# A change to a kernel

A Trainium2 kernel in raw Bass. Each change is traced through the code before it is run; then its result is given, and at the end why.

## The inputs

From the reference program:

~~~python
kernel_name = 'mk_vit_tower_d1_tok_img256_2c0ea5'
~~~

The reference program's inputs, by name, type and shape:

~~~text
x: float32 [4, 64, 512, 64]
L0_tok_W: float32 [256, 1152]
L0_attn_W_qkv: float32 [256, 768]
L0_attn_b_qkv: float32 [768]
L0_attn_W_out: float32 [256, 256]
L0_attn_b_out: float32 [256]
L0_ffn_router_w: float32 [8, 256]
L0_ffn_w1: float32 [8, 256, 256]
L0_ffn_b1: float32 [8, 256]
L0_ffn_w2: float32 [8, 256, 256]
L0_ffn_b2: float32 [8, 256]
~~~

## The kernel

This version passes the check below. Parts that the changes do not touch are left out, as marked.

~~~python
from contextlib import ExitStack
import concourse.bass as bass
from concourse import mybir
F32 = mybir.dt.float32
F32R = mybir.dt.float32r
F16 = mybir.dt.float16
I32 = mybir.dt.int32
U32 = mybir.dt.uint32
ALU = mybir.AluOpType
ACT = mybir.ActivationFunctionType
AX = mybir.AxisListType
ds = bass.ds
P = 128
B, C, T, V = 4, 64, 512, 64
D = 256
E = 8
PATCH, STRIDE = 16, 8
NPATCH = T // STRIDE
NT = V * NPATCH
TILES = NT // P
ALL = B * TILES
CHUNK_TILES = 4
CHUNKS = TILES // CHUNK_TILES
CT = CHUNK_TILES * P
KC = C * PATCH // P
ROWS = CT // V * STRIDE // 2 + STRIDE // 2
XC = ROWS * V
XQ = XC // 4
DC = D // P
FREQ = [(0, f) for f in range(PATCH // 2 + 1)] + [(1, f) for f in range(1, PATCH // 2)]
KW = len(FREQ) * C // P
WS = 64.0
KS = 256.0
EPS_LN, EPS_DIV, EPS_NORM = 1e-5, 1e-7, 1e-12
BLOCK = 256
NBLOCKS = 2 * (B * NT // BLOCK + E - 1)
LIST_BLOCKS = B * NT // BLOCK
CAP = B * NT + BLOCK
LISTS = 2 * E
XR = 2 * D + 4
RING = 12
TR = 6
LEAD = TILES + 8
HA = 8
STEPS = ALL + LEAD + 13
SETS = [(0, NBLOCKS // 2), (NBLOCKS // 2, NBLOCKS // 2)]
LATE_COUNT = STEPS - 4
YR = 6
SETUP_LOADS = 16
UC = 3
assert sum(n for _, n in SETS) == NBLOCKS and (SETS[0][1] - E + 1) * BLOCK >= B * NT and YR == 2 * UC
assert LATE_COUNT == ALL + LEAD + 9
def build(nc, a, out):
    ctx = ExitStack()
    with ctx:
        def sb(name, shape, dt, of=ctx):
            return of.enter_context(nc.sbuf_tensor(name, shape, dt))
        def sem(name):
            return ctx.enter_context(nc.semaphore(name))
        xs_rows = [nc.dram_tensor(f"xs_rows{x}", (E * CAP, XR // 2), F32, kind="Internal").ap() for x in range(2)]
        h_rows = nc.dram_tensor("h_rows", (B * NT, D), F32, kind="Internal").ap()
# ... lines 62 to 80 left out
        pick = sb("pick", [P, 2], F32)
        eps_ln = sb("eps_ln", [P, 1], F32)
        iota_e = sb("iota_e", [P, E], F32)
        region0 = sb("region0", [P, LISTS], F32)
# ... lines 85 to 95 left out
        st2 = sb("st2", [P, 4, 6], F32)
        mv2 = sb("mv2", [P, 4, 2], F32)
        sd2 = sb("sd2", [P, 4], F32)
        rstd2 = sb("rstd2", [P, 4], F32)
        norm_by2 = sb("norm_by2", [P, 2, 4], F32)
# ... lines 101 to 105 left out
        r_q = sb("r_q", [P, 4], F32)
# ... lines 107 to 112 left out
        before = sb("before", [P, LISTS], F16)
# ... lines 114 to 186 left out
        def tail(rows, x, dt=F32):
            return rows[:, :, 2 * D:XR].bitcast(dt)[:, :, x]
        def turned(x, d, t, n=1):
            at = t % LEAD * P
            return xnT[:, x, d, at:at + n * P]
        bank = [ctx.enter_context(nc.psum_tensor(f"bank{n}", [P, 512], F32)) for n in range(8)]
        def half(n, s):
            return bank[n][:, D * s:D * s + D]
# ... lines 195 to 219 left out
        p2_made, p1_made, q_rooted = sem("p2_made"), sem("p1_made"), sem("q_rooted")
        p2_used, p1_used, r_q_made = sem("p2_used"), sem("p1_used"), sem("r_q_made")
        var2_made, sd2_made, rstd2_made, h_added = sem("var2_made"), sem("sd2_made"), sem("rstd2_made"), sem("h_added")
        xn2_made, xn2_hi_made, xn2_lo_made = sem("xn2_made"), sem("xn2_hi_made"), sem("xn2_lo_made")
        rows_stored = [sem(f"rows_stored{n}") for n in range(RING)]
# ... lines 225 to 240 left out
        def all_meet(eng, k):
            settled(eng)
            eng.drain().then_inc(phase_end, 1)
            eng.wait_ge(phase_end, 5 * k)
            settled(eng)
        def settled(eng):
            eng.sem_inc(waited, 1)
        def three(eng, o, hi, lo, w_hi, w_lo, first, last, free=False):
            eng.matmul(o, hi, w_hi, start=first, stop=False, skip_group_check=free)
            eng.matmul(o, lo, w_hi, start=False, stop=False, skip_group_check=free)
            return eng.matmul(o, hi, w_lo, start=False, stop=last, skip_group_check=free)
        def before_last(i):
            return 32 * ((i - UC) // UC)
        SLOTS = range(NBLOCKS + 3)
        def second(n):
            return n >= SETS[1][0]
        def pieces_at(s):
            return [j for j in (2 * s, 2 * s + 1) if 0 <= j < 10]
        def chain_at(s):
            b, k = divmod(s - TILES, TILES)
            return (b, k) if s >= TILES and b < B else (None, None)
        ALONE = LEAD - 4
        def turn_at(t):
            return half(7 if t < ALONE else 1, 0)
        LAST = (B - 1) * TILES
        LAST_TURN = LAST - 6
        def p2_at(u):
            return half(2 if u >= LAST and u % 2 else 6, 0)
        def p1_at(u):
            return half(3 if u >= LAST and u % 2 else 7, 0)
        def turn_2_at(t):
            return half(1 if t >= LAST_TURN else 6, 0).bitcast(F16)
        def p_free(u):
            return u - 1 if u >= LAST + 2 else u
        def row_tile(t):
            return slice(t * P, t * P + P)
        block = ctx.enter_context(nc.Block())
        @block.sync
        def _(sp):
            def load(o, i):
                sp.dma_start(o, i).then_inc(loaded, 16)
# ... lines 282 to 301 left out
            def load_x(c, q):
                sp.wait_ge(x_hi_done, 4 * (c - 1) + q + 1)
                sp.wait_ge(x_lo_done, 4 * (c - 1) + q + 1)
                sp.dma_start(x_raw[:, q, :], a["x"][c][:, q * XQ:(q + 1) * XQ]).then_inc(x_in[q], 16)
            def spill(t):
                sp.wait_ge(h_kept, t + 1)
                sp.dma_start(h_rows[row_tile(t), :], h_a[:, t % HA, :]).then_inc(h_spilled[t % HA], 16)
            def load_h(t):
                sp.wait_ge(h_spilled[t % HA], 16 * (t // HA) + 16)
                if t >= RING:
                    sp.wait_ge(out_stored[t % RING], 16 * (t // RING))
                sp.dma_start(h_b[:, t % RING, :], h_rows[row_tile(t), :]).then_inc(h_in[t % RING], 16)
            def store_base(t):
                sp.wait_ge(h_added, t + 1)
                sp.dma_start(out[row_tile(t), :], h_b[:, t % RING, :]).then_inc(out_stored[t % RING], 16)
# ... lines 317 to 333 left out
            def tiles_landed(ring, each, first, last):
                for t in range(first, last):
                    sp.wait_ge(ring[t % RING], each * (t // RING + 1))
            def store_pads(slot):
                sp.wait_ge(pads_made, 1)
                for l in range(slot * E, slot * E + E):
                    at = sp.value_load(pad_u[0:1, l:l + 1], min_val=0, max_val=E * CAP - BLOCK)
                    sp.dma_start(xs_rows[slot][ds(at, BLOCK), :].rearrange("(h p) d -> p h d", p=P), nothing).then_inc(pads_stored, 16)
                sp.dma_start(xs_rows[slot][E * CAP - BLOCK:E * CAP, :]
                             .rearrange("(h p) d -> p h d", p=P), nothing).then_inc(pads_stored, 16)
# ... lines 344 to 359 left out
            def slot(n):
                if n == 0:
                    load_block(0)
                    load_block(1)
                if n + 2 < NBLOCKS:
                    load_block(n + 2)
                if n == 0:
                    store_pads(1)
            for q in range(4):
                load_x(1, q)
            for s in range(STEPS):
                u = s - LEAD
                if 0 <= s - 1 < ALL:
                    spill(s - 1)
                if 1 <= s and s + 7 < ALL:
                    load_x((s + 7) // 4, (s + 7) % 4)
                if 0 <= u + 3 < ALL:
# ... lines 377 to 387 left out
        def _(pe):
# ... lines 389 to 422 left out
            def keys(t):
                ahead = t + 2 if ALONE <= t + 1 < ALL else t + 1
                pe.wait_ge(xnT_hi_made, ahead)
                pe.wait_ge(xnT_lo_made, ahead)
                if t >= 1:
                    pe.wait_ge(k2_made, t)
                o = half(1, 1)
                for d in range(DC):
                    three(pe, o, turned(0, d, t), turned(1, d, t), w_k[:, 0, d, :], w_k[:, 1, d, :], d == 0, False)
                pe.matmul(o, first2[:, :], row_k[:, :], start=False, stop=True).then_inc(k_made, 1)
            def add_kx(t):
                pe.wait_ge(k2_hi_made, t + 1)
                pe.wait_ge(k2_lo_made, t + 1)
                if t % TILES == 0 and t > 0:
                    pe.wait_ge(kx_kept, t // TILES)
                for c in range(DC):
# ... lines 439 to 442 left out
            def queries(G):
                if G >= 1:
                    pe.wait_ge(q_rooted, G)
                if G >= 4:
                    pe.wait_ge(ranks_read, G - 3)
                for f in range(DC):
                    for d in range(DC):
                        w_hi, w_lo = [w_q[:, x, d, f * P:f * P + P] for x in range(2)]
                        mm = three(pe, bank[4 + f][:, :], w_hi, w_lo, turned(0, d, 4 * G, 4), turned(1, d, 4 * G, 4),
                                   d == 0, d == 1)
                mm.then_inc(q_made, 1)
# ... lines 454 to 488 left out
            def turn_2(t):
                pe.wait_ge(xn2_lo_made, t + 1)
                if t < LAST_TURN:
                    pe.wait_ge(p2_used, t + 6)
                else:
                    pe.wait_ge(k2_made, ALL)
                    pe.wait_ge(xn2T_made, t)
                o = turn_2_at(t)
                for x in range(4):
                    mm = pe.transpose(o[:, x * P:x * P + P], xrow[:, t % RING, x * P:x * P + P], ident16[:, :])
                mm.then_inc(xn2_turned, 1)
            def embed(g):
                s, par = g % 4, g // 4 % 2
                if s == 0:
                    pe.wait_ge(x_hi_done, g + 4)
                    pe.wait_ge(x_lo_done, g + 4)
                if g >= 1:
                    pe.wait_ge(h_kept, g)
                b, k = chain_at(g)
                if k == 7:
                    pe.wait_ge(kxT_kept, b + 1)
                if k == 8 or g == TILES + 8:
                    pe.wait_ge(m_ready, b + 1)
                o = half(0, 0)
                for k in range(KC):
                    at = k % 4 * XQ + (2 * s + k // 4) * V
                    hi, lo = x_hi[:, par, at:at + P], x_lo[:, par, at:at + P]
                    mm = three(pe, o, hi, lo, w_tok[:, 0, k, :], w_tok[:, 1, k, :], k == 0, k == KC - 1)
                    if k == KC // 2 - 1 and g >= LEAD + 6:
                        turn_2(g - LEAD - 6)
                mm.then_inc(h_made, 1)
            def route(G):
                pe.wait_ge(xn2T_made, 4 * G + 4)
                if G + 3 < ALL // 4:
                    pe.wait_ge(q2_made, G + 4)
                if G >= 1:
                    pe.wait_ge(ranks_read, G)
                for t in range(4 * G, 4 * G + 4):
                    o = logits_at[:, E * (t % 4):E * (t % 4) + E]
                    for d in range(DC):
                        hi, lo = [xn2T[:, t % TR, (2 * x + d) * P:(2 * x + d) * P + P] for x in range(2)]
                        mm = three(pe, o, hi, lo, w_r[:, 0, d, :], w_r[:, 1, d, :], d == 0, d == 1)
                mm.then_inc(logits_made, 1)
# ... lines 532 to 542 left out
            def turn_kx(b):
                pe.wait_ge(kx_kept, b + 1)
                pe.wait_ge(h_kept, min(b * TILES + TILES + 7, ALL))
                for c in range(DC):
                    for d in range(DC):
                        mm = pe.transpose(bank[0][:, d * D + c * P:d * D + c * P + P], kxs[:, c, d * P:d * P + P], ident[:, :])
                mm.then_inc(kx_turned, 1)
                pe.wait_ge(k4_added, (b + 1) * TILES)
                pe.wait_ge(q2_made, b * CHUNKS + 1)
                for c in range(DC):
                    mm = pe.matmul(norms_at[:, 2 * c:2 * c + 2], k4acc[:, b % 2, c * P:c * P + P], ones32[:, :],
                                   start=True, stop=True)
                mm.then_inc(norms_made, 1)
# ... lines 556 to 561 left out
                                       start=d == 0, stop=d == 1)
                mm.then_inc(m_summed, 1)
            def count(o, chunks):
                pe.wait_ge(before_made, chunks)
                pe.matmul(o[:, 0:LISTS], ones16[:, :], before[:, :], start=True, stop=True).then_inc(counts_made, 1)
            def turn_block(n):
                if n == 0:
                    pe.wait_ge(m_ready, B)
                if n >= 1:
                    pe.wait_ge(xT_made, n)
                pe.wait_ge(xg_in[n % UC], 16 * (n // UC) + 16)
                o = bank[0][:, :].bitcast(F16)
                for hh in range(2):
                    for x in range(4):
                        mm = pe.transpose(o[:, x * BLOCK + hh * P:x * BLOCK + hh * P + P],
                                          xg[n % UC][:, hh, x * P:x * P + P], ident16[:, :])
                mm.then_inc(xg_turned, 1)
            def expert(n):
                return pe.value_load(blk_e[0:1, n:n + 1], min_val=0, max_val=E - 1)
            def up(n, e):
                if n == 0:
                    pe.wait_ge(w_lo_made, 10)
                    pe.wait_ge(xn2T_made, ALL)
                    pe.wait_ge(p2_used, ALL)
                    pe.wait_ge(p1_used, ALL)
                pe.wait_ge(xT_made, n + 1)
                if n >= 2:
                    pe.wait_ge(gelu_made, n - 1)
                for f in range(DC):
                    for d in range(DC):
                        w_hi, w_lo = [w_1[:, x, ds(e, 1), d, f * P:f * P + P].rearrange("p o n -> p (o n)")
                                      for x in range(2)]
                        mm = three(pe, half(1 + n % 2, f), w_hi, w_lo, xT[n % UC][:, d, :], xT[n % UC][:, 2 + d, :],
                                   d == 0, d == 1)
                mm.then_inc(up_made, 1)
            def down(n, e):
                pe.wait_ge(g_split, n + 1)
                if n >= 1:
                    pe.wait_ge(y_made, n)
                for hh in range(2):
                    o = half(3, hh)
                    for f in range(DC):
                        hi, lo = [x[n % UC][:, f * BLOCK + hh * P:f * BLOCK + hh * P + P] for x in (g_hi, g_lo)]
                        w_hi, w_lo = [w_2[:, x, ds(e, 1), f, :].rearrange("p o n -> p (o n)") for x in range(2)]
                        three(pe, o, hi, lo, w_hi, w_lo, f == 0, False)
                    mm = pe.matmul(o, first2[:, :], row_2[:, ds(e, 1), :].rearrange("p o n -> p (o n)"),
                                   start=False, stop=True)
                mm.then_inc(down_made, 1)
            expert_of = {}
            def slot(n):
                if n < NBLOCKS:
                    turn_block(n)
                if 0 <= n - 1 < NBLOCKS:
                    expert_of[n - 1] = expert(n - 1)
                    up(n - 1, expert_of[n - 1])
                if 0 <= n - 2 < NBLOCKS:
                    down(n - 2, expert_of[n - 2])
            for s in range(STEPS):
                u = s - LEAD
                if s < ALL:
                    embed(s)
                if s >= ALL and u - 6 < LAST_TURN:
                    turn_2(u - 6)
                if 0 <= s - 4 < ALL:
                    turn(s - 4)
                if 0 <= s - 6 < ALL:
                    add_kx(s - 6)
                if 0 <= u < ALL:
                    product_1(u)
                    product_2(u)
                if LAST_TURN <= u - 6 < ALL:
                    turn_2(u - 6)
                if 0 <= s - 5 < ALL:
                    keys(s - 5)
                if s % 4 == 0 and 0 <= u + 4 < ALL:
                    queries((u + 4) // 4)
                if s % 4 == 2 and 0 <= u - 10 < ALL:
                    route((u - 10) // 4)
                b, k = chain_at(s)
                if k == 6:
                    turn_kx(b)
                if k == 7:
                    sum_m(b)
                if s % 4 == 3 and 0 <= u + 1 < ALL:
                    sum_norms((u + 1) // 4)
                if s % 4 == 3 and 0 <= u - 11 < ALL:
                    ranks((u - 11) // 4)
                if s == LATE_COUNT:
                    pe.wait_ge(p1_used, ALL)
                    count(bank[7], ALL // 4)
            for n in SLOTS:
                slot(n)
            all_meet(pe, 2)
        @block.scalar
        def _(act):
            def w_tok_high(j):
                act.wait_ge(w_made, j + 1)
                for k in (2 * j, 2 * j + 1):
                    ins = act.activation(w_tok[:, 0, k, :], half(j, k % 2), ACT.Copy)
                ins.then_inc(w_kept, 1)
            w_tok_high(0)
            w_tok_high(1)
            for q in range(4):
                act.wait_ge(x_in[q], 16)
                act.activation(x_hi[:, 0, q * XQ:(q + 1) * XQ], x_raw[:, q, :], ACT.Copy).then_inc(x_hi_done, 1)
            w_tok_high(2)
            w_tok_high(3)
            act.wait_ge(w_made, KC // 2 + 2)
            act.activation(w_vo32[:], bank[4][:, :].rearrange("p (c n) -> p c n", c=DC), ACT.Copy)
            act.activation(bvo[:], half(5, 0), ACT.Copy).then_inc(w_kept, 1)
            all_meet(act, 1)
            def normalise(t):
                act.wait_ge(rstd_made, t // 4 + 1)
                if t >= 2:
                    act.wait_ge(xn_turned, t - 1)
                    act.wait_ge(xn_lo_made, t - 1)
                if t >= 4:
                    act.wait_ge(kx_added, t - 3)
                settled(act)
                act.activation(xn32[:, t % 2, :], h_a[:, t % HA, :], ACT.Identity, scale=rstd[:, t % 4:t % 4 + 1],
                               bias=norm_by[:, 1, t % 4:t % 4 + 1]).then_inc(xn_made, 1)
                act.wait_ge(xn_made, t + 1)
                act.activation(xn_hi[:, t % 4, 0:D], xn32[:, t % 2, :], ACT.Copy).then_inc(xn_hi_made, 1)
            def keys_high(t):
                act.wait_ge(k_scaled, t + 1)
                if t >= 2:
                    act.wait_ge(kx_added, t - 1)
                act.activation(k2_hi[:, t % 2, :], k2[:, t % 2, :], ACT.Copy, scale=k_scale[:, t % 2:t % 2 + 1])\
                   .then_inc(k2_hi_made, 1)
            def fourth_keys(t):
                if t >= 2:
                    act.wait_ge(k4_added, t - 1)
                act.activation(k4[:, t % 2, :], k2[:, t % 2, :], ACT.Square, scale=k_scale[:, t % 2:t % 2 + 1])\
                   .then_inc(k4_made, 1)
            def x_high(c, q):
                act.wait_ge(x_in[q], 16 * c + 16)
                if c >= 2:
                    act.wait_ge(h_made, 4 * (c - 1))
                act.activation(x_hi[:, c % 2, q * XQ:(q + 1) * XQ], x_raw[:, q, :], ACT.Copy).then_inc(x_hi_done, 1)
            def keep_h(g):
                act.wait_ge(h_made, g + 1)
                if g >= HA:
                    act.wait_ge(h_spilled[g % HA], 16 * (g // HA))
                act.activation(h_a[:, g % HA, :], half(0, 0), ACT.Copy).then_inc(h_kept, 1)
            def xnT_high(t):
                act.wait_ge(xn_turned, t + 1)
                if t >= LEAD:
                    act.wait_ge(p1_made, t - LEAD + 1)
                at = t % LEAD * P
                act.activation(xnT[:, 0, :, at:at + P], turn_at(t).rearrange("p (c t) -> p c t", c=DC), ACT.Copy)\
                   .then_inc(xnT_hi_made, 1)
            def square_keys(t):
                act.wait_ge(k_made, t + 1)
                if t >= 2:
                    act.wait_ge(k2_lo_made, t - 1)
                act.activation(k2[:, t % 2, :], half(1, 1), ACT.Square, scale=1.0 / WS, accum_out=k2s[:, t % 2:t % 2 + 1])\
                   .then_inc(k2_made, 1)
            def squares(G):
# ... lines 720 to 722 left out
                for f in range(DC):
                    ins = act.activation(q2[:, G % 2, f, :], bank[4 + f][:, :], ACT.Square, scale=1.0 / WS,
                                         bias=col_q[:, f:f + 1])
                ins.then_inc(q2_made, 1)
            def fourth_powers(G):
                act.wait_ge(q2_made, G + 1)
                if G >= 1:
                    act.wait_ge(q4_summed, G)
                if G % CHUNKS == 1:
                    act.wait_ge(m_ready, G // CHUNKS + 1)
                act.activation(q4[:].rearrange("p c t -> p (c t)"), q2[:, G % 2].rearrange("p c t -> p (c t)"), ACT.Square)\
                   .then_inc(q4_made, 1)
            def q4_high(G):
                act.wait_ge(q4_summed, G + 1)
                if G >= 1:
                    act.wait_ge(s4_made, G)
                act.activation(q4_hi[:], q4s[:], ACT.Copy).then_inc(q4_hi_made, 1)
            def q2_high(u):
                act.wait_ge(q2_made, u // 4 + 1)
                if u >= 2:
                    act.wait_ge(p2_made, u - 1)
                at = u % 4 * P
                act.activation(q2_hi[:, u % 2], q2[:, u // 4 % 2, :, at:at + P], ACT.Copy).then_inc(q2_hi_made, 1)
            def root_norms(G):
                act.wait_ge(s4_made, G + 1)
                if G >= 1:
                    act.wait_ge(r_q_made, G)
                act.activation(q_n[:, :], s4_at[:, 0:8:2], ACT.Sqrt).then_inc(q_rooted, 1)
            def normalise_2(t):
                s = t % 4
# ... lines 753 to 756 left out
                act.activation(xn2_32[:, t % 2, :], h_b[:, t % RING, :], ACT.Identity, scale=rstd2[:, s:s + 1],
                               bias=norm_by2[:, 1, s:s + 1]).then_inc(xn2_made, 1)
            def finish_rows(t):
                s = t % 4
                hi_ = h_b[:, t % RING, :]
                act.activation(hi_, hi_, ACT.Identity, scale=norm_by2[:, 0, s:s + 1], bias=norm_by2[:, 1, s:s + 1])\
                   .then_inc(h_added, 1)
                act.wait_ge(xn2_made, t + 1)
                if t >= RING:
                    act.wait_ge(rows_stored[t % RING], 32 * (t // RING))
                act.activation(xrow[:, t % RING, 0:D], xn2_32[:, t % 2, :], ACT.Copy).then_inc(xn2_hi_made, 1)
            def keep_turned(t):
                act.wait_ge(xn2_turned, t + 1)
                if t >= TR:
                    act.wait_ge(logits_made, (t - TR) // 4 + 1)
                act.activation(xn2T[:, t % TR, :], turn_2_at(t), ACT.Copy).then_inc(xn2T_made, 1)
            def weights_high(j):
                act.wait_ge(stage_in[j % 3], 16 * (j // 3) + 16)
                w, e = (w_1, w_2)[j % 2], (j - 2) // 2 * 2
                act.activation(w[:, 0, e:e + 2].rearrange("p e c d -> p (e c d)"), stage[j % 3], ACT.Copy, scale=WS)\
                   .then_inc(w_hi_made, 1)
            def gelu(n):
                e = act.value_load(blk_e[0:1, n:n + 1], min_val=0, max_val=E - 1)
                act.wait_ge(up_made, n + 1)
                if n >= UC:
                    act.wait_ge(g_split, n - UC + 1)
                for f in range(DC):
                    ins = act.activation(g32[n % UC][:, f * BLOCK:f * BLOCK + BLOCK], half(1 + n % 2, f), ACT.Gelu,
                                         scale=1.0 / WS, bias=col_1[:, ds(e, 1), f:f + 1].rearrange("p o n -> p (o n)"))
                ins.then_inc(gelu_made, 1)
            def tanh(n):
                act.wait_ge(xg_in[n % UC], 16 * (n // UC) + 16)
                if n >= YR:
                    act.wait_ge(gates_made, n - YR + 1)
                act.activation(tanh_g[:, n % YR, :], tail(xg[n % UC], 0), ACT.Tanh, scale=0.5 / WS).then_inc(tanh_made, 1)
            def keep_y(n):
                act.wait_ge(down_made, n + 1)
                act.wait_ge(gates_made, n + 1)
                if n >= YR:
                    act.wait_ge(y_stored[n % UC], before_last(n))
                for hh in range(2):
                    ins = act.activation(y[n % YR][:, hh * D:hh * D + D], half(3, hh), ACT.Copy,
                                         scale=gate[:, n % YR, hh:hh + 1])
                ins.then_inc(y_made, 1)
            def slot(n):
                if n == 1:
                    act.wait_ge(blocks_made, 1)
                    settled(act)
                if n == SETS[1][0] + 1:
                    act.wait_ge(blocks_made, 2)
                    settled(act)
                if 0 <= n - 1 < NBLOCKS:
                    gelu(n - 1)
                if n < NBLOCKS:
                    tanh(n)
                if 0 <= n - 2 < NBLOCKS:
                    keep_y(n - 2)
            for s in range(STEPS):
                u = s - LEAD
                if 0 <= u - 5 < ALL:
                    normalise_2(u - 5)
                if 0 <= s - 6 < ALL:
                    keys_high(s - 6)
                if 0 <= s - 4 < ALL:
                    normalise(s - 4)
                if 0 <= s - 6 < ALL:
                    fourth_keys(s - 6)
                if s % 4 == 0 and 0 <= u < ALL:
                    root_norms(u // 4)
                if 0 <= u - 6 < LAST_TURN:
                    keep_turned(u - 6)
                if s < ALL:
                    keep_h(s)
                if 0 <= s - 4 < ALL:
                    xnT_high(s - 4)
                if 0 <= u - 5 < ALL:
                    finish_rows(u - 5)
                if s // 4 + 1 < ALL // 4:
                    x_high(s // 4 + 1, s % 4)
                if 0 <= u + 1 < ALL:
                    q2_high(u + 1)
                if LAST_TURN <= u - 6 < ALL:
                    keep_turned(u - 6)
                if s % 4 == 1 and 0 <= u + 3 < ALL:
                    squares((u + 3) // 4)
                    fourth_powers((u + 3) // 4)
                if s % 4 == 2 and 0 <= u + 2 < ALL:
                    q4_high((u + 2) // 4)
                if s % 4 == 0 and 0 <= u - 4 < ALL:
                    act.wait_ge(var2_made, (u - 4) // 4 + 1)
                    act.activation(sd2[:, :], mv2[:, :, 1], ACT.Sqrt, bias=eps_ln[:, 0:1]).then_inc(sd2_made, 1)
                if s % 4 == 3 and s < ALL:
                    act.wait_ge(var_made, s // 4 + 1)
                    act.activation(sd[:, :], mv[:, :, 1], ACT.Sqrt, bias=eps_ln[:, 0:1]).then_inc(sd_made, 1)
                if 0 <= s - 5 < ALL:
                    square_keys(s - 5)
                b, k = chain_at(s)
                if k == 6:
                    act.wait_ge(kx_turned, b + 1)
                    act.wait_ge(q4_summed, b * CHUNKS + 1)
                    act.activation(kxT[:], bank[0][:, :], ACT.Copy).then_inc(kxT_kept, 1)
                    act.wait_ge(norms_made, b + 1)
                    act.activation(minv[:, 0, :], norms_at[:, 0:4:2], ACT.Sqrt).then_inc(norms_rooted, 1)
                for j in pieces_at(s - ALL - 9):
                    if j >= 2:
                        weights_high(j)
            for n in SLOTS:
                slot(n)
            all_meet(act, 2)
        @block.vector
        def _(dve):
            f_c = xnT[:].rearrange("p a c t -> p (a c t)").bitcast(F32)[:, 0:KW * KC * P]
            coef = x_raw[:, 0, 128:256]
            pair = x_raw[:, 0, 256:320]
            dve.memset(ones_r[:, :].bitcast(F32), 1.0)
            dve.memset(ones32[:, :], 1.0)
            dve.memset(ones16[:, :], 1.0)
            dve.memset(xn_hi[:, :, D:D + 1], 1.0)
            dve.memset(xn_lo[:, :, D:D + 1], 0.0)
            dve.memset(before[:, :], 0.0)
            dve.memset(cnt[:, :, :], 0.0)
            dve.memset(eps_ln[:, :], EPS_LN)
            dve.drain()
            dve.wait_ge(coef_loaded, 64)
            dve.tensor_copy(ident16[:, :], ident[:, :])
            dve.tensor_copy(earlier[:, :], x_raw[:, 0, 0:P])
            for j in range(KC // 2):
                t = PATCH // (KC // 2)
                dve.tensor_tensor(f_c.rearrange("p (q t c) -> p q t c", q=KW, c=C)[:, :, j * t:j * t + t, :],
                                  coef.rearrange("p (q t) -> p q t", q=KW)[:, :, j * t:j * t + t]
                                  .unsqueeze(3).to_broadcast([P, KW, t, C]),
                                  pair.unsqueeze(1).unsqueeze(1).to_broadcast([P, KW, t, C]), ALU.mult).then_inc(coef_made, 1)
            dve.wait_ge(loaded, 16 * SETUP_LOADS)
            dve.tensor_copy(ids_f[:, :], ids_0[:, :])
            bv_col = scr[:, 5648:5652]
            for c in range(DC):
                ins = dve.tensor_copy(scr[:, 5652 + c * P:5652 + c * P + P], bv_col[:, 2 + c:3 + c].to_broadcast([P, P]))
            ins.then_inc(coef_made, 1)
            dve.tensor_scalar(first2[:, :], ones16[:, :], pick[:, 0:1], None, ALU.mult)
            dve.drain()
            dve.scalar_tensor_tensor(out=first2[:, :], in0=ones16[:, :], scalar=pick[:, 1:2], in1=first2[:, :],
                                     op0=ALU.mult, op1=ALU.add)
            w_qkv = scr[:, 2048:3584].rearrange("p (c n) -> p c n", c=DC)
            w_r32 = scr[:, 4608:4624].rearrange("p (c n) -> p c n", c=DC)
            b_qkv = scr[:, 4624:5392]
            b_out = scr[:, 5392:5648]
            means = w_means
            tmp = scr[:, 2304:2560]
            for x in range(2):
                for c in range(DC):
                    dve.tensor_reduce(means[:, 2 * x + c:2 * x + c + 1], w_qkv[:, c, x * D:x * D + D], AX.X, ALU.add)
                dve.tensor_reduce(means[:, 4 + x:5 + x], b_qkv[:, x * D:x * D + D], AX.X, ALU.add)
# ... lines 909 to 919 left out
            def split(hi, lo, x):
                dve.drain()
                dve.tensor_copy(hi, x)
                dve.drain()
                dve.tensor_tensor(lo, x, hi, ALU.subtract)
            def rows(o, x, hi, lo):
                split(hi, lo, x)
                dve.drain()
                dve.tensor_scalar(o, hi, pick[:, 0:1], None, ALU.mult)
                dve.drain()
                dve.scalar_tensor_tensor(out=o, in0=lo, scalar=pick[:, 1:2], in1=o, op0=ALU.mult, op1=ALU.add)
# ... lines 931 to 936 left out
            def w_tok_low(j):
                dve.wait_ge(w_kept, j + 1)
                for k in (2 * j, 2 * j + 1):
                    dve.tensor_tensor(w_tok[:, 1, k, :], half(j, k % 2), w_tok[:, 0, k, :].bitcast(F32), ALU.subtract)
# ... lines 941 to 957 left out
            def variances(mv, st, made):
                dve.drain()
                for s in range(4):
                    ins = dve.bn_aggr(mv[:, s, :], st[:, s, :])
                ins.then_inc(made, 1)
            def scales(sd, rstd, norm_by, mv, rooted, value, made):
                dve.wait_ge(rooted, value)
                dve.reciprocal(rstd[:, :], sd[:, :])
                dve.drain()
                dve.tensor_scalar(norm_by[:, 0, :], rstd[:, :], 1.0, None, ALU.add)
                dve.scalar_tensor_tensor(out=norm_by[:, 1, :], in0=mv[:, :, 0], scalar=-1.0, in1=rstd[:, :],
                                         op0=ALU.mult, op1=ALU.mult).then_inc(made, 1)
            def xn_low(t):
                dve.wait_ge(xn_hi_made, t + 1)
                dve.tensor_tensor(xn_lo[:, t % 4, 0:D], xn32[:, t % 2, :], xn_hi[:, t % 4, 0:D], ALU.subtract)\
                   .then_inc(xn_lo_made, 1)
            def k2_low(t):
                dve.wait_ge(k2_hi_made, t + 1)
                dve.scalar_tensor_tensor(out=k2_lo[:, t % 2, :], in0=k2[:, t % 2, :], scalar=k_scale[:, t % 2:t % 2 + 1],
                                         in1=k2_hi[:, t % 2, :], op0=ALU.mult, op1=ALU.subtract).then_inc(k2_lo_made, 1)
            def x_low(c, q):
                dve.wait_ge(x_hi_done, 4 * c + q + 1)
                dve.tensor_tensor(x_lo[:, c % 2, q * XQ:(q + 1) * XQ], x_raw[:, q, :],
                                  x_hi[:, c % 2, q * XQ:(q + 1) * XQ].bitcast(F32), ALU.subtract).then_inc(x_lo_done, 1)
            def h_stats(g):
                dve.wait_ge(h_kept, g + 1)
                settled(dve)
                dve.bn_stats(st[:, g % 4, :], h_a[:, g % HA, :])
            def xnT_low(t):
                dve.wait_ge(xnT_hi_made, t + 1)
                at = t % LEAD * P
                dve.tensor_tensor(xnT[:, 1, :, at:at + P], turn_at(t).rearrange("p (c t) -> p c t", c=DC),
                                  xnT[:, 0, :, at:at + P], ALU.subtract).then_inc(xnT_lo_made, 1)
            def key_scale(t):
                s = t % 2
                dve.wait_ge(k2_made, t + 1)
                dve.tensor_scalar(k_eps[:, :], k2s[:, s:s + 1], EPS_DIV, 1.0 / KS, ALU.add, ALU.mult)
                dve.drain()
                if t >= 2:
                    dve.wait_ge(k4_made, t - 1)
                dve.reciprocal(k_scale[:, s:s + 1], k_eps[:, :]).then_inc(k_scaled, 1)
            def keep_kx(b):
                dve.wait_ge(kx_added, (b + 1) * TILES)
                if b >= 1:
                    dve.wait_ge(kx_turned, b)
                settled(dve)
                for c in range(DC):
                    ins = dve.tensor_copy(kxs[:, c, :], bank[2 + c][:, 0:D + 1])
                ins.then_inc(kx_kept, 1)
            def sum_q4(G):
                dve.wait_ge(q4_made, G + 1)
                dve.tensor_tensor(q4s[:], q4[:, 0, :], q4[:, 1, :], ALU.add).then_inc(q4_summed, 1)
            def q4_low(G):
                dve.wait_ge(q4_hi_made, G + 1)
                dve.tensor_tensor(q4_lo[:], q4s[:], q4_hi[:].bitcast(F32), ALU.subtract).then_inc(q4_split, 1)
            def q2_low(u):
                dve.wait_ge(q2_hi_made, u + 1)
                at = u % 4 * P
                dve.tensor_tensor(q2_lo[:, u % 2], q2[:, u // 4 % 2, :, at:at + P], q2_hi[:, u % 2].bitcast(F32),
                                  ALU.subtract).then_inc(q2_split, 1)
            def invert_norms(b):
                dve.wait_ge(norms_rooted, b + 1)
                dve.tensor_scalar(minv[:, 1, :], minv[:, 0, :], 1.0 / KS, EPS_NORM, ALU.mult, ALU.max)
                dve.drain()
                dve.reciprocal(minv[:, 0, :], minv[:, 1, :])
                dve.drain()
                dve.tensor_scalar(minv[:, 1, :], minv[:, 0, :], 1.0 / (KS * float(NT) ** 0.5), None, ALU.mult)
            def make_m(b):
                dve.wait_ge(m_summed, b + 1)
                for c in range(DC):
                    dve.scalar_tensor_tensor(out=m32[:, c, :], in0=bvo[:, :], scalar=kxs[:, c, D:D + 1], in1=half(0, c),
                                             op0=ALU.mult, op1=ALU.add)
                dve.drain()
                for c in range(DC):
                    dve.tensor_scalar(m_at[:, b % 2, 0, c, :], m32[:, c, :], minv[:, 1, c:c + 1], None, ALU.mult)
                dve.drain()
                for c in range(DC):
                    ins = dve.scalar_tensor_tensor(out=m_at[:, b % 2, 1, c, :], in0=m32[:, c, :], scalar=minv[:, 1, c:c + 1],
                                                   in1=m_at[:, b % 2, 0, c, :].bitcast(F32), op0=ALU.mult, op1=ALU.subtract)
                ins.then_inc(m_ready, 1)
            def add_attention(u):
                hi_ = h_b[:, u % RING, :]
                dve.wait_ge(p2_made, u + 1)
                dve.wait_ge(h_in[u % RING], 16 * (u // RING) + 16)
                dve.scalar_tensor_tensor(out=att[:, u % 2, :], in0=p2_at(u), scalar=r_q[:, u % 4:u % 4 + 1], in1=hi_,
                                         op0=ALU.mult, op1=ALU.add).then_inc(p2_used, 1)
                dve.wait_ge(p1_made, u + 1)
                dve.wait_ge(p2_used, u + 1)
                settled(dve)
                dve.scalar_tensor_tensor(out=hi_, in0=p1_at(u), scalar=1.0 / WS, in1=att[:, u % 2, :],
                                         op0=ALU.mult, op1=ALU.add).then_inc(p1_used, 1)
                dve.wait_ge(p1_used, u + 1)
                settled(dve)
                dve.bn_stats(st2[:, u % 4, :], hi_)
            def scales_of_queries(G):
                dve.wait_ge(q_rooted, G + 1)
                dve.tensor_scalar(q_guard[:, :], q_n[:, :], EPS_NORM * EPS_DIV, None, ALU.max)
                dve.drain()
                dve.reciprocal(r_q[:, :], q_guard[:, :]).then_inc(r_q_made, 1)
            def xn2_low(t):
                dve.wait_ge(xn2_hi_made, t + 1)
                dve.tensor_tensor(xrow[:, t % RING, D:2 * D], xn2_32[:, t % 2, :], xrow[:, t % RING, 0:D], ALU.subtract)\
                   .then_inc(xn2_lo_made, 1)
            def choose(G):
                r = 4 * G % RING
                rows = xrow[:, r:r + 4, :]
                dve.wait_ge(logits_made, G + 1)
                settled(dve)
                for s in range(4):
                    dve.max(top[:, s, :], logits_at[:, E * s:E * s + E])
                dve.drain()
                for s in range(4):
                    ins = dve.max_index(top_i[:, s, :], top[:, s, :], logits_at[:, E * s:E * s + E])
                ins.then_inc(logits_read, 1)
                dve.tensor_tensor(tail(rows, 0), top[:, :, 0], top[:, :, 1], ALU.subtract)
                dve.tensor_copy(tail(rows, 1, U32), ids_f[:, :])
                dve.drain()
                dve.tensor_scalar(ids_f[:, :], ids_f[:, :], float(CT), None, ALU.add)
                dve.tensor_copy(e_now[:, :, :], top_i[:, :, 0:2])
                dve.drain()
                dve.tensor_tensor(hot[:].rearrange("p t s e -> p (t s) e"),
                                  iota_e[:, :].unsqueeze(1).to_broadcast([P, 8, E]),
                                  e_now[:].rearrange("p t s -> p (t s)").unsqueeze(2).to_broadcast([P, 8, E]),
                                  ALU.is_equal).then_inc(sel_made, 1)
            def read_ranks(G):
                dve.wait_ge(ranks_made, G + 1)
                dve.tensor_tensor(pos[:, :, :], ranks_at, region0[:, :].unsqueeze(1).to_broadcast([P, 4, LISTS]), ALU.add)\
                   .then_inc(ranks_read, 1)
            def place(G):
                dve.tensor_reduce(chunk_sel[:, :], hot[:].rearrange("p t s e -> p (s e) t"), AX.X, ALU.add)
                dve.drain()
                dve.tensor_tensor(before[:, :], before[:, :], chunk_sel[:, :], ALU.add).then_inc(before_made, 1)
                dve.tensor_tensor(hot_pos[:, :, :, :], hot[:, :, :, :], pos[:].rearrange("p t (s e) -> p t s e", s=2), ALU.mult)
                dve.drain()
                dve.tensor_reduce(slot_f[:, :, :], hot_pos[:, :, :, :], AX.X, ALU.add)
                dve.drain()
                if G >= 2:
                    for t in range(4 * (G - 2), 4 * (G - 1)):
                        dve.wait_ge(rows_stored[t % RING], 32 * (t // RING + 1))
                    settled(dve)
                dve.tensor_copy(slot_u[:, G % 2, :, :], slot_f[:, :, :]).then_inc(slots_made, 1)
            def weights_low(j):
                w, e = (w_1, w_2)[j % 2], (j - 2) // 2 * 2
                dve.wait_ge(w_hi_made, j - 1)
                dve.scalar_tensor_tensor(out=w[:, 1, e:e + 2].rearrange("p e c d -> p (e c d)"), in0=stage[j % 3], scalar=WS,
                                         in1=w[:, 0, e:e + 2].rearrange("p e c d -> p (e c d)"),
                                         op0=ALU.mult, op1=ALU.subtract).then_inc(w_lo_made, 1)
            def biases_down(j):
                hi, lo = [g[:].rearrange("p n d -> p (n d)")[:, 0:4 * D] for g in (g_hi_all, g_lo_all)]
                dve.wait_ge(stage_in[j % 3], 16 * (j // 3) + 16)
                dve.tensor_scalar(stage[j % 3], stage[j % 3], WS, None, ALU.mult)
                rows(row_2[:, j * 4:j * 4 + 4, :].rearrange("p e d -> p (e d)"), stage[j % 3], hi, lo)
                dve.drain().then_inc(w_lo_made, 1)
# ... lines 1111 to 1131 left out
            N = SETS[0][1]
            ge, ge_by = [ge_all[:, n, :].rearrange("p (n e) -> p n e", e=E) for n in range(2)]
            row0, n_valid = [per_block_all[:, n, :] for n in range(2)]
            def per_block(o, by):
                dve.drain()
                dve.tensor_tensor(ge_by, ge, by.unsqueeze(1).to_broadcast([P, N, E]), ALU.mult)
                dve.drain()
                dve.tensor_reduce(o, ge_by, AX.X, ALU.add)
# ... lines 1140 to 1151 left out
            def block_masks(k):
                now = slice(k * N, k * N + N)
                valid, invalid = [ge_all[:, 1, 2 * N * n:2 * N * n + 2 * N].rearrange("p (n h) -> p n h", h=2)
                                  for n in range(2)]
                per_block(n_valid, adj[:, 1, :])
                dve.drain()
                dve.scalar_tensor_tensor(out=n_valid, in0=n_valid, scalar=cnt[:, k, 0:1], in1=row0,
                                         op0=ALU.add, op1=ALU.subtract)
                dve.drain()
                dve.tensor_tensor(valid, n_valid.unsqueeze(2).to_broadcast([P, N, 2]),
                                  iota_h[:, :].unsqueeze(1).to_broadcast([P, N, 2]), ALU.is_gt)
                dve.drain()
                dve.tensor_scalar(mask[:, now, :], valid, -1.0, None, ALU.mult)
                dve.tensor_scalar(invalid, valid, -1.0, 1.0, ALU.mult, ALU.add)
                if k == 0:
                    dve.wait_ge(spare_in, 16)
                dve.drain()
                dve.tensor_tensor(spare_u[:, now, :], invalid, spare[:, now, :], ALU.mult)
                dve.drain()
            def turned_block(n):
                dve.wait_ge(xg_turned, n + 1)
                if n >= UC:
                    dve.wait_ge(up_made, n - UC + 1)
                dve.tensor_copy(xT[n % UC].rearrange("p c t -> p (c t)"), bank[0][:, :].bitcast(F16)).then_inc(xT_made, 1)
            def split_g(n):
                s = n % UC
                dve.wait_ge(gelu_made, n + 1)
                if n >= UC:
                    dve.wait_ge(down_made, n - UC + 1)
                dve.tensor_copy(g_hi[s], g32[s])
                dve.drain()
                dve.tensor_tensor(g_lo[s], g32[s], g_hi[s], ALU.subtract).then_inc(g_split, 1)
            def gates(n):
                s, r = n % UC, n % YR
                if n >= YR:
                    dve.wait_ge(y_stored[s], before_last(n))
                dve.wait_ge(tanh_made, n + 1)
                dve.tensor_scalar(gate[:, r, :], tanh_g[:, r, :], (-0.5 if second(n) else 0.5) / WS, 0.5 / WS, ALU.mult, ALU.add)
                dve.tensor_tensor(kept_id[:, :], tail(xg[s], 1, U32), mask[:, n, :].bitcast(U32), ALU.bitwise_and)
                dve.drain()
                dve.tensor_tensor(row_at[:, r, :], kept_id[:, :], spare_u[:, n, :], ALU.bitwise_or).then_inc(gates_made, 1)
            def slot(n):
                if n < NBLOCKS:
                    turned_block(n)
                if 0 <= n - 1 < NBLOCKS:
                    split_g(n - 1)
                if n < NBLOCKS:
                    gates(n)
                if n == 4:
                    block_counts(1)
                if n == 8:
                    block_rows(1)
                if n == 12:
                    block_masks(1)
            for s in range(STEPS):
                u = s - LEAD
                b, k = chain_at(s)
                if k == 6:
                    keep_kx(b)
                if 0 <= u - 1 < ALL:
                    add_attention(u - 1)
                if s % 4 == 0 and 0 <= u - 4 < ALL:
                    variances(mv2, st2, var2_made)
                if s % 4 == 0 and 0 <= u - 12 < ALL:
                    read_ranks((u - 12) // 4)
                if s % 4 == 2 and 0 <= u + 2 < ALL:
                    sum_q4((u + 2) // 4)
                if s % 4 == 3 and 0 <= u - 11 < ALL:
                    choose((u - 11) // 4)
                if s == LATE_COUNT + 1:
                    dve.memset(nothing, 0.0)
                    dve.wait_ge(kx_added, ALL)
                    dve.wait_ge(k4_added, ALL)
                    keep_counts(bank[7])
                    block_counts(0)
                    block_rows(0)
                    block_masks(0)
                if 0 <= s - 6 < ALL:
                    k2_low(s - 6)
                if 0 <= s - 4 < ALL:
                    xn_low(s - 4)
                if s % 4 == 3 and s // 4 + 1 < ALL // 4:
                    x_low(s // 4 + 1, 3)
                if s < ALL:
                    h_stats(s)
                if 0 <= s - 4 < ALL:
                    xnT_low(s - 4)
                if s % 4 == 3 and s < ALL:
                    variances(mv, st, var_made)
                if 0 <= u - 5 < ALL:
                    xn2_low(u - 5)
                if 0 <= u + 1 < ALL:
                    q2_low(u + 1)
                if s % 4 < 3 and s // 4 + 1 < ALL // 4:
                    x_low(s // 4 + 1, s % 4)
                if s % 4 == 0:
                    if 0 <= u < ALL:
                        scales_of_queries(u // 4)
                    if 0 <= u - 4 < ALL:
                        if u >= 8:
                            dve.wait_ge(h_added, u - 4)
                        scales(sd2, rstd2, norm_by2, mv2, sd2_made, (u - 4) // 4 + 1, rstd2_made)
                    if 0 <= u - 12 < ALL:
                        place((u - 12) // 4)
                if s % 4 == 2 and 0 <= u + 2 < ALL:
                    q4_low((u + 2) // 4)
                if 0 <= s - 5 < ALL:
                    key_scale(s - 5)
                if s % 4 == 3 and s < ALL:
                    if s >= 7:
                        dve.wait_ge(xn_made, s - 3)
                    scales(sd, rstd, norm_by, mv, sd_made, s // 4 + 1, rstd_made)
                if k == 7:
                    invert_norms(b)
                    make_m(b)
                for j in pieces_at(s - ALL - 9):
                    if j >= 2:
                        weights_low(j)
                    else:
                        biases_down(j)
            for n in SLOTS:
                slot(n)
            all_meet(dve, 2)
        @block.gpsimd
        def _(pool):
            all_meet(pool, 1)
            def add_k4(t):
                p = t // TILES % 2
                pool.wait_ge(k4_made, t + 1)
                if t % TILES == 0:
                    if t >= 2 * TILES:
                        pool.wait_ge(norms_made, t // TILES - 1)
                    settled(pool)
                    pool.tensor_copy(k4acc[:, p, :], k4[:, t % 2, :]).then_inc(k4_added, 1)
                else:
                    pool.wait_ge(k4_added, t)
                    settled(pool)
                    pool.tensor_tensor(k4acc[:, p, :], k4acc[:, p, :], k4[:, t % 2, :], ALU.add).then_inc(k4_added, 1)
            def scatter(t):
                pool.wait_ge(slots_made, t // 4 + 1)
                settled(pool)
                for x in range(2):
                    pool.indirect_dma_start(xs_rows[x], bass.IndirectOffsetOnAxis(slot_u[:, t // 4 % 2, t % 4, x:x + 1], 0),
                                            xrow[:, t % RING, :].bitcast(F32), None).then_inc(rows_stored[t % RING], 16)
            def tiles_landed(ring, first, last):
                for t in range(first, last):
                    pool.wait_ge(ring[t % RING], 16 * (t // RING + 1))
            def add_block(n):
                r = n % YR
                pool.wait_ge(y_made, n + 1)
                if n == 0:
                    tiles_landed(out_stored, ALL - RING, ALL)
                if n == SETS[1][0]:
                    for x in range(UC):
                        pool.wait_ge(y_stored[x], 32 * len(range(x, n, UC)))
                elif n >= UC:
                    pool.wait_ge(y_stored[n % UC], 32 * (n // UC))
                settled(pool)
                for hh in range(2):
                    pool.indirect_dma_start(out, bass.IndirectOffsetOnAxis(row_at[:, r, hh:hh + 1], 0),
                                            y[r][:, hh * D:hh * D + D], None, compute_op=ALU.add)\
                        .then_inc(y_stored[n % UC], 16)
            for s in range(STEPS):
                u = s - LEAD
                if 0 <= s - 6 < ALL:
                    add_k4(s - 6)
                if 0 <= u - 13 < ALL:
                    scatter(u - 13)
            for n in SLOTS[3:]:
                add_block(n - 3)
            all_meet(pool, 2)
def kernel(x, L0_tok_W, L0_attn_W_qkv, L0_attn_b_qkv, L0_attn_W_out, L0_attn_b_out, L0_ffn_router_w,
# ... lines 1324 to 1327 left out
    def cols(w, n):
        return w.reshape(n, P, -1).transpose(1, 0, 2)
# ... lines 1330 to 1380 left out
    ins = {k: nc.dram_tensor(k + "_in", v.shape, F32, kind="ExternalInput").ap() for k, v in arrays.items()}
    out = nc.dram_tensor("out", (B * NT + UC * BLOCK, D), F32, kind="ExternalOutput").ap()
# ... lines 1383 to 1387 left out
~~~

## The check

Each version is built for the chip and then run in the instruction-level simulator with its race detector on. The run must end, and the outputs must be finite and agree with the reference within bounds. A version can fail by a data race, a semaphore race, a deadlock, NaN or inf, wrong values, a read of memory that it has not written, or a refusal by the build. The simulator fills memory that was never written with NaN and refuses most reads of bytes that still belong to an earlier tile.

## Change 1, to the kernel above

~~~diff
--- before.py
+++ after.py
@@ -620,6 +620,8 @@
                 u = s - LEAD
                 if s < ALL:
                     embed(s)
+                if s % 4 == 2 and 0 <= u - 10 < ALL:
+                    route((u - 10) // 4)
                 if s >= ALL and u - 6 < LAST_TURN:
                     turn_2(u - 6)
                 if 0 <= s - 4 < ALL:
@@ -635,8 +637,6 @@
                     keys(s - 5)
                 if s % 4 == 0 and 0 <= u + 4 < ALL:
                     queries((u + 4) // 4)
-                if s % 4 == 2 and 0 <= u - 10 < ALL:
-                    route((u - 10) // 4)
                 b, k = chain_at(s)
                 if k == 6:
                     turn_kx(b)
@@ -823,6 +823,9 @@
                     fourth_keys(s - 6)
                 if s % 4 == 0 and 0 <= u < ALL:
                     root_norms(u // 4)
+                if s % 4 == 0 and 0 <= u - 4 < ALL:
+                    act.wait_ge(var2_made, (u - 4) // 4 + 1)
+                    act.activation(sd2[:, :], mv2[:, :, 1], ACT.Sqrt, bias=eps_ln[:, 0:1]).then_inc(sd2_made, 1)
                 if 0 <= u - 6 < LAST_TURN:
                     keep_turned(u - 6)
                 if s < ALL:
@@ -842,9 +845,6 @@
                     fourth_powers((u + 3) // 4)
                 if s % 4 == 2 and 0 <= u + 2 < ALL:
                     q4_high((u + 2) // 4)
-                if s % 4 == 0 and 0 <= u - 4 < ALL:
-                    act.wait_ge(var2_made, (u - 4) // 4 + 1)
-                    act.activation(sd2[:, :], mv2[:, :, 1], ACT.Sqrt, bias=eps_ln[:, 0:1]).then_inc(sd2_made, 1)
                 if s % 4 == 3 and s < ALL:
                     act.wait_ge(var_made, s // 4 + 1)
                     act.activation(sd[:, :], mv[:, :, 1], ACT.Sqrt, bias=eps_ln[:, 0:1]).then_inc(sd_made, 1)
@@ -1210,14 +1210,12 @@
                     keep_kx(b)
                 if 0 <= u - 1 < ALL:
                     add_attention(u - 1)
+                if 0 <= s - 6 < ALL:
+                    key_scale(s - 6)
                 if s % 4 == 0 and 0 <= u - 4 < ALL:
                     variances(mv2, st2, var2_made)
                 if s % 4 == 0 and 0 <= u - 12 < ALL:
                     read_ranks((u - 12) // 4)
-                if s % 4 == 2 and 0 <= u + 2 < ALL:
-                    sum_q4((u + 2) // 4)
-                if s % 4 == 3 and 0 <= u - 11 < ALL:
-                    choose((u - 11) // 4)
                 if s == LATE_COUNT + 1:
                     dve.memset(nothing, 0.0)
                     dve.wait_ge(kx_added, ALL)
@@ -1230,6 +1228,8 @@
                     k2_low(s - 6)
                 if 0 <= s - 4 < ALL:
                     xn_low(s - 4)
+                if s % 4 == 2 and 0 <= u + 2 < ALL:
+                    sum_q4((u + 2) // 4)
                 if s % 4 == 3 and s // 4 + 1 < ALL // 4:
                     x_low(s // 4 + 1, 3)
                 if s < ALL:
@@ -1255,8 +1255,8 @@
                         place((u - 12) // 4)
                 if s % 4 == 2 and 0 <= u + 2 < ALL:
                     q4_low((u + 2) // 4)
-                if 0 <= s - 5 < ALL:
-                    key_scale(s - 5)
+                if s % 4 == 2 and 0 <= u - 10 < ALL:
+                    choose((u - 10) // 4)
                 if s % 4 == 3 and s < ALL:
                     if s >= 7:
                         dve.wait_ge(xn_made, s - 3)
~~~

### Trace

1. Hunks in order, with TILES=32, ALL=128, LEAD=40, STEPS=181, LAST_TURN=90.
 - PE: `route` moves from after `queries` to just after `embed(s)`. It touches xn2T, logits_at, logits_made, ranks_read and q2_made.
 - ACT: the sd2 square root moves from late in the step to just after `root_norms`. It touches mv2, sd2, var2_made and sd2_made.
 - DVE: `key_scale(s - 5)` at the step's end becomes `key_scale(s - 6)` after `add_attention`. It touches k2s, k_eps, k_scale and k_scaled.
 - DVE: `sum_q4` moves behind `k2_low` and `xn_low` (q4, q4s).
 - DVE: `choose` moves from early in s%4==3 (u-11) to late in s%4==2 (u-10). It touches logits_at, top, hot, ids_f and the xrow tails.

2. Does the earlier `route(G)` wait on something later than itself? It runs at u=4G+10. `xn2T_made >= 4G+4` comes from `keep_turned(4G+3)` in ACT step u=4G+9. `q2_made >= G+4` comes from `squares(G+3)`, also at u=4G+9. `ranks_read >= G` comes from `read_ranks(G-1)` at u=4G+8. For G=0 the step is s=50, for G=15 s=110, for G=31 s=174. At G=31 tile 127 is turned at u=133, after the products, and kept in that ACT step, one before u=134. Every producer is in an earlier step.

3. Does `route` lose an order on its memory? xn2T slots are protected by `act.wait_ge(logits_made, (t - TR) // 4 + 1)`. At u=4G+10, `keep_turned(4G+4)` needs G routes, which are past. logits_at is placed in an omitted line. The q2_made wait keeps `route` after `squares`, and `queries(G+4)` at u=4G+12 waits for `ranks_read >= G+1`. Both waits travel inside their functions.

4. `turn_kx` runs at s=32b+38, also s%4==2, and writes norms_at. It followed `route` and still does. Could the moved `choose` newly meet norms_at in a bank? Before the change, `choose` at s=32b+39 preceded `invert_norms`, and its printed wait was only logits_made. The DVE waits ahead of it, p1_made and k2_made, concern PE work ahead of `turn_kx`. No printed order is lost. The bank placement is omitted, so this relation stays partly unseen.

5. Can the earlier square root stop ACT for ever? At u=4G+4 it waits for `var2_made >= G+1`. DVE reaches `variances` after `add_attention(u-1)`, which needs PE products of step s-1, and `key_scale(s-6)`, which needs `square_keys(s-6)` from ACT step s-1. Neither needs ACT step s. At u=4, s=44, this is tile 3's product and key 38. At u=128, s=168, the key functions are over. No cycle appears.

6. Are sd2 and mv2 safe? The next `variances` follows `scales`, which waited on sd2_made. The previous reader of sd2 is earlier on DVE than the var2_made increment. norm_by2 is still protected by `dve.wait_ge(h_added, u - 4)`; `finish_rows(u-5)` on ACT depends only on work ahead of that wait.

7. `key_scale(t)` now runs in step t+6. `keys_high(t)` is in ACT step t+6 and waits `k_scaled >= t+1`; DVE reaches it before `k2_low(t)`, which waits k2_hi_made. For t=0, s=6; for t=60, s=66; for t=127, s=133. ACT's preceding `normalise_2` serves tiles from earlier scale groups (its waits are partly omitted). At k=6 `keep_kx` asks for `kx_added >= 32b+32`, finished by `add_kx(32b+31)` in PE step s-1.

8. Does the delayed read of k2s meet an overwrite? `square_keys(t+2)` waits `k2_lo_made >= t+1`, and `k2_low(t)` follows `key_scale(t)`. Overwriting k_scale waits `k4_made >= t-1`; `fourth_keys(t-2)` follows `keys_high(t-2)` on ACT, a strict FIFO as the Trainium skill states under queue depths. The drain between k_eps and the reciprocal remains.

9. `sum_q4(G)` needs q4 from ACT step s-1. Ahead of it are k2_hi_made and xn_hi_made, both produced early in ACT step s, before `q4_high`. Old q4s reads ended at `q4_hi_made`, waited for by `q4_low(G-1)`.

10. `choose(G)`: PE runs `route(G)` after `embed`, whose inner `turn_2(4G+4)` needs `xn2_low` from u=4G+9 and p2_used from the start of DVE's step. The old hot is read by `ranks(G-1)`, ended by `read_ranks(G-1)`, and by `place(G-1)`, both at u=4G+8. The xrow tails of tiles 4G-12..4G-9 are free because `place(G-1)` waits their rows_stored; G=3 checks as tiles 0..3 in `place(2)`. `place(G)` at u=4G+12 still follows. `sum_norms` waits are omitted; `choose` stays behind `q4_low`, as before.

11. The riskiest new access is `choose` overwriting xrow tails a step earlier, closed by `dve.wait_ge(rows_stored[t % RING], 32 * (t // RING + 1))` in `place(G-1)`. No printed line leads to a fault; a pass is the forecast, with the omitted bank layout as the residual doubt.

Verdict before the run: it passes the check (chance of passing: 86 in 100).

### Result

The version failed with a data race.

~~~text
RaceCondition: Single-core race (core 0)
READ(r_q) without proper synchronization with prior op WRITE(r_q) which is DVE instruction #412, but this READ is only synchronized with DVE instructions through #411.
Prior Instruction I-41918 : DVE Reciprocal out=[dt.float32@r_q_set:[[4, 128], [1, 4]]] in=[dt.float32@q_guard_set:[[4, 128], [1, 4]]]  update:S[r_q_made]++1
Current Instruction I-41921 : DVE TensorScalarPtr wait:S[h_in0]>=16 out=[dt.float32@att_set:[[512, 128], [1, 256]]] in=[dt.float32@bank6_set:[[512, 128], [1, 256]], dt.float32@r_q_set:[[4, 128], [1, 1]], dt.float32@h_b_set:[[3072, 128], [1, 256]]] op0=AluOpType.mult reverse0=False op1=AluOpType.add reverse1=False apply_transpose=False is_tensor_scalar_addr=False is_scalar_tensor_tensor=True is_tensor_tensor_scan=False negate_second_output=False  update:S[p2_used]++1
~~~

## Trying a fix

DVE instruction #412 is the reciprocal of `scales_of_queries`. The current read is the first operation of `add_attention`, with `r_q[:, u % 4:u % 4 + 1]` as scalar, and it is covered only through #411. The wait on `h_in0` with value 16 and the adjacent numbering fit tile 0. `scales_of_queries(0)` runs at s=40. There `scales` needs u >= 4 and `place` u >= 12, so the only drain behind the reciprocal was the one in `key_scale(s - 5)`. The change moved that call to `key_scale(s - 6)`, behind the read at s=41. Neither `p2_made` nor `h_in` follows `r_q_made`. Later groups keep the drain of `scales`. A repair must complete the `r_q` write before the read. A drain beside the producer serves every group and keeps `key_scale` where the change put it. `k_scale` is covered through `k2_hi_made`, and `hot` through `ranks_made`.

~~~diff
--- before.py
+++ after.py
@@ -1055,4 +1055,5 @@
                 dve.drain()
                 dve.reciprocal(r_q[:, :], q_guard[:, :]).then_inc(r_q_made, 1)
+                dve.drain()
             def xn2_low(t):
                 dve.wait_ge(xn2_hi_made, t + 1)
~~~

The new drain stands between the `r_q` reciprocal and every `add_attention` that reads it, as the lost one did for group 0. It waits only for earlier DVE work and changes no semaphore count, so it adds no cycle. The other moved pairs still have waits or drains of their own. The remaining risk is a second fault that the first one hid, likely in the left-out waits or bank placement around `choose` and `route`; a pass is expected. Chance of passing: 87 in 100.

The patched version passed the check.

The pass confirms that a completed reciprocal before the next read of `r_q` is enough for the simulator; the patched version was not run on a chip. The patch cures the fault and keeps every move. From group 1 on, the drain of `scales` already covered the write, so the new one is redundant there. A wait on `r_q_made` in `add_attention` would also do. "`hot` through `ranks_made`" likely holds, but rests on the left-out `ranks`.

## Why change 1 failed

Program order on one VectorE queue does not make a written value safe to read. The Trainium skill's VectorE page has the case: a [P,1] scalar operand written by the preceding DVE op, with no semaphore, was measured stale on trn2. Before the change, a drain later in the same step stood between the write and the read for group 0. A chip is at risk too, though a late p2_made or h_in could hide it; not run.

The trace in hindsight. Step 8 is where it went wrong. It noted that "The drain between k_eps and the reciprocal remains", which is true inside `key_scale`, but looked at this drain only for k_eps. It also served whatever stood before it in the step, and step 7 moved the call without asking what that was.

No step visited `scales_of_queries` or the r_q read in `add_attention`. Walking DVE's instructions for the first group would have shown the gap; a middle trip hides it. The only printed wait on r_q_made, in `root_norms`, is on ACT and starts at group 1.

The step numbers for `route` in step 2 and for `choose` and `place` in step 10 hold. Step 11 ranked the xrow tails as riskiest, while the unprotected access was r_q. Its sentence "No printed line leads to a fault" is false: `scales_of_queries`, `add_attention` and the condition on `scales(sd2, ...)` are all printed. The forecast of a pass fell with it. Step 9's sentence "Old q4s reads ended at `q4_hi_made`" is false too, though harmless here: `q4_low(G-1)` itself reads `q4s` after that wait, and that read stays ahead of `sum_q4(G)` on DVE with drains between them. The patched version leaves `key_scale` where the change put it, so the move was sound once the lost drain was supplied.

To carry over. When a block containing a `drain` moves on a VectorE queue, list the writes that no other drain or wait completes before their next use on that same engine. Include the first and last trips, where guarded neighbours that also drain may be switched off.
